# A change to a kernel

A Trainium2 kernel in raw Bass. Each change is traced through the code before it is run; then its result is given, and at the end why.

## The inputs

From the reference program:

~~~python
kernel_name = 'mk_macaron_d1_jaxref_r8_06abbe'
_drawn_inputs = setup_inputs
def setup_inputs(seed: int=0):
    np.random.seed(seed)
    _w = jnp.asarray
    def _L0_attn_setup():
        import jax, jax.numpy as jnp
        import numpy as np
        EMBED = 128
        HEADS = 16
        key = jax.random.key(seed)
        ks = jax.random.split(key, 6)
        N, S = (1, 512)
        half = EMBED // 2
        x = jax.random.normal(ks[0], (N, S, EMBED), dtype=jnp.float32)
        Wq = jax.random.normal(ks[1], (half, half), dtype=jnp.float32) * 0.02
        Wk = jax.random.normal(ks[2], (half, half), dtype=jnp.float32) * 0.02
        Wv = jax.random.normal(ks[3], (half, half), dtype=jnp.float32) * 0.02
        Wo = jax.random.normal(ks[4], (EMBED, half), dtype=jnp.float32) * 0.02
        bo = jnp.zeros((EMBED,), dtype=jnp.float32)
        return {'x': x, 'Wq': Wq, 'Wk': Wk, 'Wv': Wv, 'Wo': Wo, 'bo': bo}
    _L0_attn_in = _L0_attn_setup()
    def _L0_ffn_setup():
        import jax, jax.numpy as jnp
        import numpy as np
        E, TOP_K, D, H = (8, 2, 128, 256)
        B, S = (2, 256)
        key = jax.random.key(seed)
        ks = jax.random.split(key, 10)
        s = 0.02
        return {'x': jax.random.normal(ks[0], (B, S, D), dtype=jnp.float32), 'gate_w': jax.random.normal(ks[1], (E, D), dtype=jnp.float32) * s, 'gate_b': jnp.zeros((E,), dtype=jnp.float32), 'w0': jax.random.normal(ks[2], (E, H, D), dtype=jnp.float32) * s, 'b0': jnp.zeros((E, H), dtype=jnp.float32), 'w1': jax.random.normal(ks[3], (E, H, D), dtype=jnp.float32) * s, 'b1': jnp.zeros((E, H), dtype=jnp.float32), 'w2': jax.random.normal(ks[4], (E, D, H), dtype=jnp.float32) * s, 'b2': jnp.zeros((E, D), dtype=jnp.float32)}
    _L0_ffn_in = _L0_ffn_setup()
    _d = {'L0_attn_x': _L0_attn_in['x'], 'L0_attn_Wq': _L0_attn_in['Wq'], 'L0_attn_Wk': _L0_attn_in['Wk'], 'L0_attn_Wv': _L0_attn_in['Wv'], 'L0_attn_Wo': _L0_attn_in['Wo'], 'L0_attn_bo': _L0_attn_in['bo'], 'L0_ffn_gate_w': _L0_ffn_in['gate_w'], 'L0_ffn_gate_b': _L0_ffn_in['gate_b'], 'L0_ffn_w0': _L0_ffn_in['w0'], 'L0_ffn_b0': _L0_ffn_in['b0'], 'L0_ffn_w1': _L0_ffn_in['w1'], 'L0_ffn_b1': _L0_ffn_in['b1'], 'L0_ffn_w2': _L0_ffn_in['w2'], 'L0_ffn_b2': _L0_ffn_in['b2']}
    _x0 = _d['L0_attn_x']
    _d['L0_attn_x'] = jax.random.normal(jax.random.fold_in(jax.random.key(seed), 1), (16, 256, 128), dtype=_x0.dtype)
    del _x0
    return _d
def setup_inputs(seed=0):
    import zlib
    import numpy as np
    out = dict(_drawn_inputs(seed))
    spreads = {'L0_attn_bo': (0.0, 0.1),
     'L0_ffn_gate_b': (0.0, 0.1),
     'L0_ffn_b0': (0.0, 0.8),
     'L0_ffn_b1': (0.0, 0.8),
     'L0_ffn_b2': (0.0, 0.1)}
    factors = {'L0_attn_Wq': 8.0,
     'L0_attn_Wk': 8.0,
     'L0_attn_Wv': 8.0,
     'L0_attn_Wo': 8.0,
     'L0_ffn_w0': 8.0,
     'L0_ffn_w1': 8.0,
     'L0_ffn_w2': 7.903}
    for name, (base, spread) in spreads.items():
        noise = np.random.default_rng([zlib.crc32(name.encode()), seed]).standard_normal(out[name].shape)
        drawn = base * np.exp(spread * noise) if base else spread * noise
        out[name] = jnp.asarray(drawn.astype(out[name].dtype))
    for name, factor in factors.items():
        out[name] = (out[name] * factor).astype(out[name].dtype)
    return out
~~~

## The kernel

This version passes the check below. Parts that the changes do not touch are left out, as marked.

~~~python
from contextlib import ExitStack
import concourse.bass as bass
from concourse import mybir
ALU = mybir.AluOpType
ACT = mybir.ActivationFunctionType
AX = mybir.AxisListType
F32 = mybir.dt.float32
F32R = mybir.dt.float32r
BF16 = mybir.dt.bfloat16
U32 = mybir.dt.uint32
I32 = mybir.dt.int32
P = 128
NB, S = 16, 256
TOKENS = NB * S
TILES = TOKENS // P
E, HID = 8, 256
CH = HID // P
UNITS = E * CH
T = 512
TG = T // P
GROUPS = TOKENS // T
NH, DH, HALF = 16, 4, 64
EPS = 1e-5
SLOTS = 256
REGION = TOKENS + SLOTS
LISTED = (2 * TOKENS + E * (SLOTS - 1)) // SLOTS
SPARE = LISTED - 2 * TOKENS // SLOTS
ROWS = E * REGION + SPARE * SLOTS
# ... lines 29 to 35 stand in the diff
def macaron(nc, x, gate_wT, gate_b, w0T, b0T, w1T, b1T, w2T, b2, wqT, wkT, wvT, woT, bo, out):
# ... lines 37 to 44 stand in the diff
        xs = sb("x_tokens", [P, TILES, P])
        ident = sb("ident", [P, P])
        identb = sb("identb", [P, P], BF16)
        before = sb("before", [P, P], BF16)
        ones = sb("ones", [P, P], BF16)
        w_table = sb("w_table", [P, E, WCOLS], F32R)
        b_table = sb("b_table", [P, E, BCOLS])
        wqk_hi, wqk_lo = sb("wqk_hi", [P, P], F32R), sb("wqk_lo", [P, P], F32R)
        wv_hi, wv_lo = sb("wv_hi", [P, HALF], F32R), sb("wv_lo", [P, HALF], F32R)
        wo_hi, wo_lo = sb("wo_hi", [P, P], F32R), sb("wo_lo", [P, P], F32R)
# ... lines 55 to 70 stand in the diff
                  dict(w0=w0T, w1=w1T, w2=w2T, b2=b2, wq=wqT, wk=wkT, wv=wvT, wo=woT, bo=bo, gate_w=gate_wT,
# ... lines 72 to 78 stand in the diff
    def sb(n, shape, dt=F32):
        return c.enter_context(nc.sbuf_tensor(f"route_{n}", shape, dt))
    def sem(n):
# ... lines 82 to 88 stand in the diff
    diff, th = sb("diff", [P, TG]), sb("th", [P, TG])
    pick, prod = sb("pick", [P, GROUPS, 2, TG, E]), sb("prod", [P, 2, TG, E])
    hot = sb("hot", [P, TG, E], BF16)
    gained, run = sb("gained", [P, E]), sb("run", [P, 2, E], BF16)
    place = sb("place", [P, 2, TG])
    w12, rows = sb("w12", [P, 2, 2 * TILES]), sb("rows", [P, 2, 2 * TILES], U32)
    spare = sb("spare", [P, 2])
    over, blocks = sb("over", [P, E, LIMITS]), sb("blocks", [P, E])
# ... lines 97 to 101 left out
    y_at = sb("y_at", [P, 2, GROUPS, 2, TG], U32)
    listed, tail_row = sb("listed", [P, 2, 2], I32), sb("tail_row", [P, 2, E], I32)
    bn_done, stats_ready, vare_ready = sem("bn_done"), sem("stats_ready"), sem("vare_ready")
    rstd_done, xn_ready = sem("rstd_done"), sem("xn_ready")
    xT_ready, xhi_done, xsplit_ready = sem("xT_ready"), sem("xhi_done"), sem("xsplit_ready")
    logits_ready, pre_done, logits_done = sem("logits_ready"), sem("pre_done"), sem("logits_done")
    top_done, diff_ready, index_done, topf_done = sem("top_done"), sem("diff_ready"), sem("index_done"), sem("topf_done")
    tanh_ready, w12_done = sem("tanh_ready"), sem("w12_done")
    match_done, hot_ready, gained_done, run_ready = sem("match_done"), sem("hot_ready"), sem("gained_done"), sem("run_ready")
    pos_ready, prod_done, place_done, rows_ready = sem("pos_ready"), sem("prod_done"), sem("place_done"), sem("rows_ready")
# ... lines 112 to 122 stand in the diff
    def dve_stats(dve, g):
        wait(dve, rstd_done, g - 1)
        for t in range(TG):
            i = nc.vector.bn_stats(stats[:, t, :], xs[:, tile(g, t), :])
# ... lines 127 to 129 left out
        for t in range(TG):
            i = nc.vector.bn_aggr(mv[:, g % 2, t, :], stats[:, t, :])
        i.then_inc(stats_ready, 1)
        dve.wait_ge(stats_ready, g + 1)
        nc.vector.tensor_scalar(vare[:, g % 2], mv[:, g % 2, :, 1], EPS, None, ALU.add).then_inc(vare_ready, 1)
    def pool_rstd(pool, g):
        pool.wait_ge(vare_ready, g + 1)
        wait(pool, xn_ready, g - 1)
        nc.gpsimd.tensor_tensor(rstd[:, g % 2], vare[:, g % 2], const["neg_half"][:], ALU.pow).then_inc(rstd_done, 1)
    def dve_norm(dve, g):
        dve.wait_ge(rstd_done, g + 1)
# ... lines 141 to 154 stand in the diff
        wait(act, logits_ready, g)
        nc.scalar.activation(x_hi[:], ps[:, bank(g), :], ACT.Copy).then_inc(xhi_done, 1)
    def dve_lo(dve, g):
        dve.wait_ge(xhi_done, g + 1)
        nc.vector.tensor_tensor(x_lo[:], ps[:, bank(g), :], x_hi[:].bitcast(F32), ALU.subtract).then_inc(xsplit_ready, 1)
    def pe_logits(pe, g):
        pe.wait_ge(xsplit_ready, g + 1)
        for t in range(TG):
            o = ps[:, bank(g), t * 2 * E:(t + 1) * 2 * E]
            pe.matmul(o, x_hi[:, t * P:(t + 1) * P], const["gw_hl"][:], start=True, stop=False)
            mm = pe.matmul(o, x_lo[:, t * P:(t + 1) * P], const["gw_h0"][:], start=False, stop=True)
        mm.then_inc(logits_ready, 1)
    def dve_top(dve, g):
        dve.wait_ge(logits_ready, g + 1)
        two = ps[:, bank(g), 0:TG * 2 * E].rearrange("p (t n e) -> p t n e", n=2, e=E)
        nc.vector.tensor_tensor(pre[:], two[:, :, 1], const["gb"][:].unsqueeze(1).broadcast_to([P, TG, E]),
                                ALU.add).then_inc(pre_done, 1)
        dve.wait_ge(pre_done, g + 1)
        nc.vector.tensor_tensor(logits[:], two[:, :, 0], pre[:], ALU.add).then_inc(logits_done, 1)
# ... lines 174 to 185 left out
        nc.vector.tensor_copy(top_f[:], top_i[:, :, 0:2]).then_inc(topf_done, 1)
# ... lines 187 to 190 left out
    def dve_weights(dve, g):
        dve.wait_ge(tanh_ready, g + 1)
        cols = slice(g * TG, (g + 1) * TG)
        nc.vector.tensor_scalar(w12[:, 0, cols], th[:], 0.25, 0.25, ALU.mult, ALU.add)
# ... lines 195 to 200 stand in the diff
        dve.wait_ge(match_done, g + 1)
        wait(dve, pos_ready, g)
        nc.vector.tensor_tensor(hot[:], pick[:, g % GROUPS, 0], pick[:, g % GROUPS, 1], ALU.add).then_inc(hot_ready, 1)
        dve.wait_ge(hot_ready, g + 1)
        nc.vector.tensor_reduce(gained[:], hot[:].rearrange("p t e -> p e t"), AX.X, ALU.add).then_inc(gained_done, 1)
        dve.wait_ge(gained_done, g + 1)
        nc.vector.tensor_tensor(run[:, (g + 1) % 2], run[:, g % 2], gained[:], ALU.add).then_inc(run_ready, 1)
    def pe_positions(pe, g):
        pe.wait_ge(hot_ready, g + 1)
        pe.wait_ge(run_ready, g + g // GROUPS + 1)
        o = ps[:, bank(g), 64:64 + TG * E]
        if g % GROUPS == GROUPS - 1:
            pe.wait_ge(run_ready, g + g // GROUPS + 2)
            pe.matmul(ps[:, bank(g), 96:96 + E], const["ones"][:], run[:, GROUPS % 2], start=True, stop=True)
        pe.matmul(o, const["before"][:], hot[:].rearrange("p t e -> p (t e)"), start=True, stop=False)
        for t in range(TG - 1):
            pe.matmul(o[:, (t + 1) * E:], const["ones"][:], hot[:, t].unsqueeze(1).broadcast_to([P, TG - 1 - t, E]),
                      start=False, stop=False)
        mm = pe.matmul(o, const["ones"][:], run[:, g % 2].unsqueeze(1).broadcast_to([P, TG, E]), start=False, stop=True)
        mm.then_inc(pos_ready, 1)
    def dve_positions(dve, g):
        dve.wait_ge(pos_ready, g + 1)
        o = ps[:, bank(g), 64:64 + TG * E].rearrange("p (t e) -> p t e", e=E)
        nc.vector.tensor_tensor(prod[:], pick[:, g % GROUPS], o.unsqueeze(1).broadcast_to([P, 2, TG, E]), ALU.mult).then_inc(prod_done, 1)
        dve.wait_ge(prod_done, g + 1)
        nc.vector.tensor_reduce(place[:], prod[:], AX.X, ALU.add).then_inc(place_done, 1)
        dve.wait_ge(place_done, g + 1)
        nc.vector.scalar_tensor_tensor(out=rows[:, :, g * TG:(g + 1) * TG], in0=top_f[:].rearrange("p t r -> p r t"),
# ... lines 229 to 234 stand in the diff
                nc.gpsimd.indirect_dma_start(out=x_rows[:, :], out_offset=to, in_=xn[:, g % RX, t, :],
                                             in_offset=None).then_inc(sent[g % RX], 16)
    def all_sent(eng, turn):
        for i in range(RX):
            eng.wait_ge(sent[i], 16 * 2 * TG * len(range(i, GROUPS * (turn + 1), RX)))
    def dve_list(dve, turn):
        last = GROUPS * (turn + 1) - 1
        dve.wait_ge(pos_ready, last + 1)
        total, done = ps[:, bank(last), 96:96 + E], 11 * turn
        nc.vector.tensor_tensor(tail_row[:, turn], total, const["base"], ALU.add).then_inc(list_ready, 1)
        nc.vector.tensor_tensor(over[:], total.unsqueeze(2).broadcast_to([P, E, LIMITS]),
                                const["limit"].unsqueeze(1).broadcast_to([P, E, LIMITS]), ALU.is_gt).then_inc(list_step, 1)
        dve.wait_ge(list_step, done + 1)
        nc.vector.tensor_reduce(blocks[:], over[:], AX.X, ALU.add).then_inc(list_step, 1)
        dve.wait_ge(list_step, done + 2)
        nc.vector.tensor_tensor(summed[:], blocks[:].unsqueeze(1).broadcast_to([P, E, E]),
                                const["upto"].rearrange("p (a b) -> p a b", b=E), ALU.mult).then_inc(list_step, 1)
        nc.vector.tensor_scalar(skip[:], blocks[:], -float(SLOTS), float(REGION), ALU.mult, ALU.add).then_inc(list_step, 1)
# ... lines 253 to 261 left out
        nc.vector.tensor_scalar(listed[:, turn, 1:2], expert[:], float(E - 1), None, ALU.min).then_inc(list_ready, 1)
        dve.wait_ge(list_step, done + 9)
        nc.vector.tensor_tensor(listed[:, turn, 0:1], start[:], const["first_row"], ALU.add).then_inc(list_ready, 1)
        nc.vector.scalar_tensor_tensor(out=closed[:], in0=ends[:], scalar=-float(SLOTS), in1=const["base"],
                                       op0=ALU.mult, op1=ALU.add).then_inc(list_step, 1)
        dve.wait_ge(list_step, done + 10)
        nc.vector.scalar_tensor_tensor(out=gap[:], in0=blocks[:], scalar=float(SLOTS), in1=closed[:],
                                       op0=ALU.mult, op1=ALU.add).then_inc(list_step, 1)
    def dve_find(dve, turn):
        dve.wait_ge(list_step, 11 * (turn + 1))
        nc.vector.tensor_tensor(gaps[:], pick[:].rearrange("p g r t e -> p (g r t) e"),
                                gap[:].unsqueeze(1).broadcast_to([P, GROUPS * 2 * TG, E]), ALU.mult).then_inc(find_step, 1)
        dve.wait_ge(find_step, 2 * turn + 1)
        nc.vector.tensor_reduce(moved[:], gaps[:], AX.X, ALU.add).then_inc(find_step, 1)
        dve.wait_ge(find_step, 2 * turn + 2)
        own = rows[:, :, turn * TILES:(turn + 1) * TILES].rearrange("p r (g t) -> p g r t", t=TG)
        nc.vector.tensor_tensor(y_at[:, turn], own, moved[:].rearrange("p (g r t) -> p g r t", r=2, t=TG),
                                ALU.subtract).then_inc(found, 1)
# ... lines 280 to 298 stand in the diff
    yT_ready, rows_done = sem("yT_ready"), sem("rows_done")
    m = {}
# ... lines 301 to 307 stand in the diff
        sb("x_lo", [P, 2, SLOTS], F32R)
        sb("silu", [P, 2, CH, SLOTS])
        sb("act", [P, 2, CH, SLOTS])
        sb("act_hi", [P, AR, CH, SLOTS], F32R)
# ... lines 312 to 329 stand in the diff
            wait(pe, free, CH * (j - 1))
            for k in range(CH):
                o = ps[:, bank, k * SLOTS:(k + 1) * SLOTS]
                pe.matmul(o, w[:, w_hi + k * P:w_hi + (k + 1) * P], hi, start=True, stop=False)
                pe.matmul(o, w[:, w_hi + k * P:w_hi + (k + 1) * P], lo, start=False, stop=False)
                mm = pe.matmul(o, w[:, w_lo + k * P:w_lo + (k + 1) * P], hi, start=False, stop=True)
            mm.then_inc(ready, 1)
    def pe_second(pe, j):
        pe.wait_ge(hi_done, j + 1)
        wait(pe, y_copied, j)
        w, o = m["w"][:, j % WR], ps[:, Y, 0:SLOTS]
        for k in range(CH):
# ... lines 342 to 345 left out
        for k in range(CH):
            mm = pe.matmul(o, w[:, W2H + k * P:W2H + (k + 1) * P], m["act_lo"][:, j % AR, k], start=False, stop=(k == CH - 1))
        mm.then_inc(y_ready, 1)
    def pe_rows(pe, j):
        pe.wait_ge(y_copied, j + 1)
        wait(pe, rows_done, j)
        for i in range(2):
            mm = pe.transpose(ps[:, YT, i * P:(i + 1) * P], m["y"][:, j % 2, i * P:(i + 1) * P], const["ident"][:])
        mm.then_inc(yT_ready, 1)
    def pe(pe, turn):
        js, own = steps(turn, AHEAD, ROW_LAG)
# ... lines 357 to 365 left out
    def act_silu(act, j, k):
        act.wait_ge(h1_ready, j + 1)
        wait(act, act_done, CH * (j - 1))
        nc.scalar.activation(m["silu"][:, j % 2, k], ps[:, H1[j % 2], k * SLOTS:(k + 1) * SLOTS], ACT.Silu,
                             bias=m["b"][:, j % WR, B1 + k:B1 + k + 1]).then_inc(silu_done, 1)
    def act_xhi(act, j):
        act.wait_ge(xT_ready, j + 1)
        wait(act, h0_ready, j - 1)
        nc.scalar.activation(m["x_hi"][:, j % 2, :], ps[:, XT, 0:SLOTS], ACT.Copy).then_inc(xhi_done, 1)
    def act_hi(act, j):
        act.wait_ge(act_done, CH * (j + 1))
        wait(act, y_ready, j - AR + 1)
        nc.scalar.activation(m["act_hi"][:, j % AR].rearrange("p k t -> p (k t)"),
                             m["act"][:, j % 2].rearrange("p k t -> p (k t)"), ACT.Copy).then_inc(hi_done, 1)
    def act_y(act, j):
        act.wait_ge(y_ready, j + 1)
        wait(act, yT_ready, j - 1)
        nc.scalar.activation(m["y"][:, j % 2, :], ps[:, Y, 0:SLOTS], ACT.Identity,
# ... lines 384 to 390 stand in the diff
            if j + AHEAD in own:
                act_xhi(act, j + AHEAD)
            if j in own:
                act_hi(act, j)
            if j - Y_LAG in own:
                act_y(act, j - Y_LAG)
    def dve_act(dve, j, k):
        dve.wait_ge(h0_ready, j + 1)
        dve.wait_ge(silu_done, CH * j + k + 1)
        wait(dve, lo_done, j - 1)
        nc.vector.scalar_tensor_tensor(out=m["act"][:, j % 2, k], in0=ps[:, H0[j % 2], k * SLOTS:(k + 1) * SLOTS],
                                       scalar=m["b"][:, j % WR, B0 + k:B0 + k + 1], in1=m["silu"][:, j % 2, k],
                                       op0=ALU.add, op1=ALU.mult).then_inc(act_done, 1)
    def dve_xlo(dve, j):
        dve.wait_ge(xhi_done, j + 1)
        nc.vector.tensor_tensor(m["x_lo"][:, j % 2, :], ps[:, XT, 0:SLOTS], m["x_hi"][:, j % 2, :].bitcast(F32),
                                ALU.subtract).then_inc(xlo_done, 1)
    def dve_lo(dve, j):
        dve.wait_ge(hi_done, j + 1)
        wait(dve, y_ready, j - AR + 1)
        nc.vector.tensor_tensor(m["act_lo"][:, j % AR], m["act"][:, j % 2], m["act_hi"][:, j % AR].bitcast(F32),
# ... lines 412 to 422 stand in the diff
            if j + AHEAD in own:
# ... lines 424 to 464 stand in the diff
    HG = NH // NJ
    KP, KM = 24, 27
    SCALE = float(P // NH) ** -0.5
    UR = NH
    SBK, O, MISC_A, MISC_B = (3, 4), 5, 6, 7
    SA = (0, 1) * 8
    def sb(n, shape, dt=F32):
        return c.enter_context(nc.sbuf_tensor(f"attn_{n}", shape, dt))
    def sem(n):
        return c.enter_context(nc.semaphore(f"attn_{n}"))
    YG = 4
    qa, ka, va = [], [], []
    ones_rows = sb("ones_rows", [3, S], BF16)
    stats, mv = sb("stats", [P, 2, 6]), sb("mv", [P, 2, 2])
    vare, rstd = sb("vare", [P, 2]), sb("rstd", [P, 2])
    xn = sb("xn", [P, 2, 2, HALF])
# ... lines 481 to 489 left out
    xT_ready, xhi_done, xT_split = sem("xT_ready"), sem("xhi_done"), sem("xT_split")
# ... lines 491 to 499 left out
    y_ready, x_updated, bias_added = sem("y_ready"), sem("x_updated"), sem("bias_added")
    gathered, scaled = [sem(f"gathered{i}") for i in range(YG)], sem("scaled")
    summed, combined = sem("summed"), sem("combined")
    def first(v, n=1):
# ... lines 504 to 511 left out
    def misc_uses(s, bank):
        uses = []
        for name in ("project", "xT", "otok0") if bank == MISC_A else ("mT", "otok1", "oTs", "out"):
            b = s + BATCH[name]
            semaphore = dict(project=rem_done, xT=xT_split, otok0=norm_done, mT=mT_copied, otok1=norm_done,
# ... lines 517 to 520 left out
    def misc_free(eng, b, bank, name):
        s = b - BATCH[name]
        before = misc_uses(s - 1, bank)
        uses = before + misc_uses(s, bank)
        at = len(before) + [u[0] for u in misc_uses(s, bank)].index(name)
        if at:
            _, _, semaphore, value = uses[at - 1]
# ... lines 528 to 532 left out
    def pe_cols(pe, b, sl, h):
# ... lines 534 to 538 left out
        for kc in range(2):
            mm = pe.matmul(ps[:, SBK[h % 2], kc * S:(kc + 1) * S], ka[sl][:, h, kc * P:(kc + 1) * P],
# ... lines 541 to 592 left out
    MISC_OTOK = (MISC_A, MISC_B)
# ... lines 594 to 920 left out
        rows = kq_dram[b].rearrange("a i (d h) t -> (a i d) (h t)", d=DH)
# ... lines 922 to 975 left out
    def run():
        nonlocal yg, pt, nm, nmr, mp, mT, oT, rsum, otok, osp, oTs
        with ExitStack() as late:
            def sb(n, shape, dt=F32):
                return late.enter_context(nc.sbuf_tensor(f"attn_{n}", shape, dt))
# ... lines 981 to 1017 left out
            def _(dve):
# ... lines 1019 to 1021 left out
                route["dve_norm"](dve, LAST)
# ... lines 1023 to 1029 left out
            def _(sp):
                sp_before(sp)
                for s in range(NB + 3):
                    sp_step(sp, s, s % 4)
    return dict(run=run)
# ... lines 1035 to 1041 stand in the diff
            return late.enter_context(nc.sbuf_tensor(f"first_{name}", shape, dt))
        def sem(name):
            return c.enter_context(nc.semaphore(f"first_{name}"))
        staged = sb("staged", [P, 3, E * HID])
# ... lines 1046 to 1049 left out
        blocks["allocate"](late, 0)
# ... lines 1051 to 1053 left out
        const_made, ident_step, before_step, iota_made = sem("const_made"), sem("ident_step"), sem("before_step"), sem("iota_made")
        empty_made, gate_hi, gate_split, numbers_done = sem("empty_made"), sem("gate_hi"), sem("gate_split"), sem("numbers_done")
        copies_done, upto_done, zeros_made, zeros_out = sem("copies_done"), sem("upto_done"), sem("zeros_made"), sem("zeros_out")
        hi_done, lo_done, b_copied = sem("hi_done"), sem("lo_done"), sem("b_copied")
        parts = []
        for i in range(6):
            w, half = divmod(i, 2)
            es = slice(half * PIECE, (half + 1) * PIECE)
# ... lines 1062 to 1094 left out
        def _(act):
# ... lines 1096 to 1111 left out
            for i, at in ((0, B0), (1, B1)):
                nc.scalar.activation(b_table[:, :, at:at + CH], staged_b[:, i].rearrange("p (e k) -> p e k", k=CH),
                                     ACT.Copy).then_inc(b_copied, 1)
            blocks["act"](act, 0)
        @block.gpsimd
        def _(pool):
            nc.gpsimd.memset(ident[:], 0.0).then_inc(ident_step, 1)
            nc.gpsimd.memset(before_f[:], 1.0).then_inc(before_step, 1)
            pool.wait_ge(ident_step, 1)
            nc.gpsimd.affine_select(out=ident[:], in_=ident[:], compare_op=ALU.not_equal, fill=1.0, base=0,
                                    pattern=[[-1, P]], channel_multiplier=1).then_inc(ident_step, 1)
            pool.wait_ge(const_made, 2)
            route["pool_rstd"](pool, 0)
            pool.wait_ge(before_step, 1)
            nc.gpsimd.affine_select(out=before_f[:], in_=before_f[:], compare_op=ALU.is_gt, fill=0.0, base=0,
                                    pattern=[[1, P]], channel_multiplier=-1).then_inc(before_step, 1)
            for cols, pattern, step in ((slice(0, 8), [[1, E]], 0), (slice(8, 24), [[SLOTS, LIMITS]], 0),
# ... lines 1129 to 1134 stand in the diff
                if g + 2 < GROUPS:
                    route["pool_rstd"](pool, g + 2)
                route["pool_send"](pool, g, range(TG // 2, TG))
# ... lines 1138 to 1149 stand in the diff
            route["dve_stats"](dve, 0)
            route["dve_norm"](dve, 0)
            dve.wait_ge(gate_hi, 3)
            nc.vector.tensor_tensor(gw_hl[:, E:2 * E], staged_gw[:], gw_hl[:, 0:E].bitcast(F32),
                                    ALU.subtract).then_inc(gate_split, 1)
# ... lines 1155 to 1161 stand in the diff
            dve.wait_ge(const_made, 2)
            nc.vector.tensor_copy(const["ones"][:], ones_f[:]).then_inc(copies_done, 1)
            dve.wait_ge(ident_step, 2)
# ... lines 1165 to 1170 stand in the diff
                if g + 2 < GROUPS:
                    dve.wait_ge(x_loaded[g + 2], 16)
                    route["dve_stats"](dve, g + 2)
# ... lines 1174 to 1176 left out
                route["dve_positions"](dve, g)
                if g + 2 < GROUPS:
                    route["dve_norm"](dve, g + 2)
# ... lines 1180 to 1186 stand in the diff
            route["dve_find"](dve, 0)
            blocks["dve"](dve, 0)
        @block.sync
        def _(sp):
            for g in range(1, GROUPS):
                sp.dma_start(x_group(g), x_dram[:, 2 * g:2 * g + 2]).then_inc(x_loaded[g], 16)
            for i in range(6):
                w, half = divmod(i, 2)
                cols = slice(half * PIECE * HID, (half + 1) * PIECE * HID)
                sp.dma_start(staged[:, w, cols], dram[("w1", "w0", "w2")[w]][:, cols]).then_inc(w_loaded[i], 16)
            for i, name in enumerate(("b0", "b1")):
                sp.dma_start(staged_b[:, i], dram[name]).then_inc(b_loaded, 16)
            with nc.allow_non_contiguous_dma("one element a partition"):
                sp.dma_start(b_table[:, :, B2:B2 + 1], dram["b2"].rearrange("e (d o) -> d e o", o=1)).then_inc(b_loaded, 16)
            sp.dma_start(bo_sb[:], dram["bo"].partition_broadcast(P)).then_inc(attn_loaded, 16)
            for dst, name in ((wqk_f[0:HALF, 0:HALF], "wk"), (wqk_f[HALF:P, 0:HALF], "wk"),
                              (wqk_f[0:HALF, HALF:P], "wq"), (wqk_f[HALF:P, HALF:P], "wq"),
                              (wv_f[0:HALF, :], "wv"), (wv_f[HALF:P, :], "wv"),
# ... lines 1205 to 1221 stand in the diff
        blocks["allocate"](late, 1)
        block = late.enter_context(nc.Block())
        @block.tensor
        def _(pe):
            blocks["pe"](pe, 1)
        @block.scalar
        def _(act):
# ... lines 1229 to 1260 stand in the diff
            sp.wait_ge(stored, 16 * NB)
def kernel(L0_attn_x, L0_attn_Wq, L0_attn_Wk, L0_attn_Wv, L0_attn_Wo, L0_attn_bo, L0_ffn_gate_w,
           L0_ffn_gate_b, L0_ffn_w0, L0_ffn_b0, L0_ffn_w1, L0_ffn_b1, L0_ffn_w2, L0_ffn_b2):
# ... lines 1264 to 1269 left out
    def head_minor(w):
        return np32(w).reshape(NH, DH, HALF).transpose(1, 0, 2).reshape(HALF, HALF)
# ... lines 1272 to 1294 left out
~~~

## The check

Each version is built for the chip and then run in the instruction-level simulator with its race detector on. The run must end, and the outputs must be finite and agree with the reference within bounds. A version can fail by a data race, a semaphore race, a deadlock, NaN or inf, wrong values, a read of memory that it has not written, or a refusal by the build. The simulator fills memory that was never written with NaN and refuses most reads of bytes that still belong to an earlier tile.

## Change 1, to the kernel above

~~~diff
--- before.py
+++ after.py
@@ -29,7 +29,9 @@
 LIMITS = TOKENS // SLOTS
 W1H, W1L, W0H, W0L, W2H, W2L = (i * HID for i in range(6))
 WCOLS = 6 * HID
-B1, B0, B2, BCOLS = 0, CH, 2 * CH, 2 * CH + 1
+B1, B0, B2, BE, BCOLS = 0, CH, 2 * CH, 2 * CH + 1, 2 * CH + 2
+FIRST, TWICE, XCOLS = P, P + 1, P + 2
+DUMP = 2 * SLOTS
 def wait(eng, sem, value):
     if value > 0:
         eng.wait_ge(sem, value)
@@ -37,8 +39,9 @@
     x_dram = x.rearrange("b (p j) d -> p b j d", j=2)
     out_dram = out.rearrange("b (p j) d -> p b j d", j=2)
     kq_dram = nc.dram_tensor("kq_pieces", [NB, 4, 2, HALF, S], BF16)
-    x_rows = nc.dram_tensor("x_rows", [ROWS, P], F32)
+    x_rows = nc.dram_tensor("x_rows", [ROWS, XCOLS], F32)
     y_rows = nc.dram_tensor("y_rows", [LISTED * SLOTS, P], F32)
+    y_tokens = nc.dram_tensor("y_tokens", [2 * TOKENS + DUMP, P], F32)
     with ExitStack() as ctx:
         def sb(name, shape, dt=F32):
             return ctx.enter_context(nc.sbuf_tensor(name, shape, dt))
@@ -55,16 +58,16 @@
         gw_hl, gw_h0 = sb("gate_w_hi_lo", [P, 2 * E], F32R), sb("gate_w_hi_0", [P, 2 * E], F32R)
         gb = sb("gate_b_sb", [P, E])
         bo_sb = sb("bo_sb", [P, P])
-        numbers_i = sb("numbers_i", [P, 98], I32)
-        numbers = sb("numbers", [P, 98])
-        zeros = sb("zeros", [P, 2 * P])
+        numbers_i = sb("numbers_i", [P, 132], I32)
+        numbers = sb("numbers", [P, 132])
+        no_rows = sb("no_rows", [P, 2, XCOLS])
         neg_half = sb("neg_half", [P, TG])
         ps = ctx.enter_context(nc.psum_tensor("ps", [P, 8, T], F32))
-        const = dict(ident=ident, before=before, ones=ones, gw_hl=gw_hl, gw_h0=gw_h0, gb=gb, neg_half=neg_half, zeros=zeros, iota=numbers[:, 0:E], limit=numbers[:, 8:8 + LIMITS],
+        const = dict(ident=ident, before=before, ones=ones, gw_hl=gw_hl, gw_h0=gw_h0, gb=gb, neg_half=neg_half, no_rows=no_rows, iota=numbers[:, 0:E], limit=numbers[:, 8:8 + LIMITS],
                      base=numbers[:, 24:24 + E], upto=numbers[:, 32:96], block=numbers[:, 96:97],
-                     first_row=numbers[:, 97:98])
+                     first_row=numbers[:, 97:98], twice=numbers[:, 98:98 + TILES], dumped=numbers[:, 130:132])
         route = router(nc, ctx, xs, const, ps, x_rows)
-        blocks = experts(nc, ctx, route, const, w_table, b_table, ps, x_rows, y_rows)
+        blocks = experts(nc, ctx, route, const, w_table, b_table, ps, x_rows, y_rows, y_tokens)
         attn = attention(nc, ctx, xs, ident, identb, wqk_hi, wqk_lo, wv_hi, wv_lo, wo_hi, wo_lo, bo_sb,
                          neg_half, kq_dram, ps, route, blocks, y_rows)
         first_ffn(nc, ctx, xs, x_dram, const, numbers_i, numbers, identb, w_table, b_table,
@@ -72,7 +75,7 @@
                        gate_b=gate_b, b0=b0T, b1=b1T),
                   (wqk_hi, wqk_lo, wv_hi, wv_lo, wo_hi, wo_lo, bo_sb), x_rows, kq_dram, route, blocks)
         attn["run"]()
-        second_ffn(nc, ctx, xs, out_dram, y_rows, route, blocks)
+        second_ffn(nc, ctx, xs, out_dram, y_tokens, route, blocks)
 def router(nc, c, xs, const, ps, x_rows):
     BANKS = ((6, 7), (2,))
     RX = 4
@@ -82,7 +85,7 @@
         return c.enter_context(nc.semaphore(f"route_{n}"))
     stats, mv = sb("stats", [P, TG, 6]), sb("mv", [P, 2, TG, 2])
     vare, rstd = sb("vare", [P, 2, TG]), sb("rstd", [P, 2, TG])
-    xn = sb("xn", [P, RX, TG, P])
+    xn = sb("xn", [P, RX, TG, XCOLS])
     x_hi, x_lo = sb("x_hi", [P, T], F32R), sb("x_lo", [P, T], F32R)
     pre, logits, top = sb("pre", [P, TG, E]), sb("logits", [P, TG, E]), sb("top", [P, TG, E])
     top_i, top_f = sb("top_i", [P, TG, E], U32), sb("top_f", [P, TG, 2])
@@ -112,11 +115,14 @@
     sent = [sem(f"sent{i}") for i in range(RX)]
     list_step, list_ready = sem("list_step"), sem("list_ready")
     find_step, found = sem("find_step"), sem("found")
+    marked, marks_blank = sem("marked"), sem("marks_blank")
     def bank(g):
         banks = BANKS[g // GROUPS]
         return banks[g % len(banks)]
     def tile(g, t):
         return g % GROUPS * TG + t
+    def blank(eng):
+        eng.memset(xn[:, :, :, FIRST:XCOLS], 0.0).then_inc(marks_blank, 1)
     def begin(dve, turn):
         wait(dve, pos_ready, GROUPS * turn)
         nc.vector.memset(run[:, 0, :], 0.0).then_inc(run_ready, 1)
@@ -141,14 +147,14 @@
         wait(dve, xT_ready, g - RX + 1)
         wait(dve, sent[g % RX], 16 * 2 * TG * (g // RX))
         for t in range(TG):
-            i = nc.vector.tensor_scalar(xn[:, g % RX, t, :], xs[:, tile(g, t), :], mv[:, g % 2, t, 0:1],
+            i = nc.vector.tensor_scalar(xn[:, g % RX, t, 0:P], xs[:, tile(g, t), :], mv[:, g % 2, t, 0:1],
                                         rstd[:, g % 2, t:t + 1], ALU.subtract, ALU.mult)
         i.then_inc(xn_ready, 1)
     def pe_transpose(pe, g):
         pe.wait_ge(xn_ready, g + 1)
         wait(pe, prod_done, g - len(BANKS[g // GROUPS]) + 1)
         for t in range(TG):
-            mm = pe.transpose(ps[:, bank(g), t * P:(t + 1) * P], xn[:, g % RX, t, :], const["ident"][:])
+            mm = pe.transpose(ps[:, bank(g), t * P:(t + 1) * P], xn[:, g % RX, t, 0:P], const["ident"][:])
         mm.then_inc(xT_ready, 1)
     def act_hi(act, g):
         act.wait_ge(xT_ready, g + 1)
@@ -195,6 +201,11 @@
         nc.vector.tensor_scalar(w12[:, 1, cols], th[:], -0.25, 0.25, ALU.mult, ALU.add).then_inc(w12_done, 1)
     def dve_pick(dve, g):
         dve.wait_ge(topf_done, g + 1)
+        if g >= GROUPS:
+            marks = xn[:, g % RX, :, FIRST:XCOLS]
+            first = g % GROUPS * TG
+            nc.vector.tensor_copy(marks[:, :, 0:1], top_f[:, :, 0:1]).then_inc(marked, 1)
+            nc.vector.tensor_copy(marks[:, :, 1:2], const["twice"][:, first:first + TG].unsqueeze(2)).then_inc(marked, 1)
         choice = top_f[:].rearrange("p t r -> p r t").unsqueeze(3).broadcast_to([P, 2, TG, E])
         nc.vector.tensor_tensor(pick[:, g % GROUPS], const["iota"].unsqueeze(1).unsqueeze(1).broadcast_to([P, 2, TG, E]), choice,
                                 ALU.is_equal).then_inc(match_done, 1)
@@ -229,6 +240,9 @@
                                        scalar=float(REGION), in1=place[:], op0=ALU.mult, op1=ALU.add).then_inc(rows_ready, 1)
     def pool_send(pool, g, ts=range(TG)):
         pool.wait_ge(rows_ready, g + 1)
+        if g < RX:
+            pool.wait_ge(marks_blank, 1)
+        wait(pool, marked, 2 * (g - GROUPS + 1))
         for t in ts:
             for r in range(2):
                 to = bass.IndirectOffsetOnAxis(ap=rows[:, r, g * TG + t:g * TG + t + 1], axis=0)
@@ -280,19 +294,23 @@
     def y_offset(turn, tile, r):
         g, t = divmod(tile, TG)
         return bass.IndirectOffsetOnAxis(ap=y_at[:, turn, g, r, t:t + 1], axis=0)
-    return dict(begin=begin, pool_rstd=pool_rstd, dve_stats=dve_stats, dve_norm=dve_norm, pe_transpose=pe_transpose,
+    return dict(begin=begin, blank=blank, pool_rstd=pool_rstd, dve_stats=dve_stats, dve_norm=dve_norm, pe_transpose=pe_transpose,
                 act_hi=act_hi, dve_lo=dve_lo, pe_logits=pe_logits, dve_top=dve_top, act_tanh=act_tanh,
                 dve_weights=dve_weights, dve_pick=dve_pick, pe_positions=pe_positions, dve_positions=dve_positions,
                 pool_send=pool_send, dve_list=dve_list, dve_find=dve_find, found=found, y_offset=y_offset, all_sent=all_sent, list_ready=list_ready, listed=listed,
                 tail_row=tail_row, w12=w12)
-def experts(nc, c, route, const, w_table, b_table, ps, x_rows, y_rows):
+def experts(nc, c, route, const, w_table, b_table, ps, x_rows, y_rows, y_tokens):
     XR, WR, AR, YR = 4, 4, 3, 3
+    IR = 6
+    W_AHEAD, AT_ONCE = 2, 13
     H1, H0, XT, Y, YT = (0, 1), (2, 3), 4, 5, 6
     AHEAD, Y_LAG, ROW_LAG = 2, 2, 3
     def sem(n):
         return c.enter_context(nc.semaphore(f"experts_{n}"))
     tails = sem("tails")
     x_in, y_out = [sem(f"x_in{i}") for i in range(XR)], [sem(f"y_out{i}") for i in range(YR)]
+    y_sent = [sem(f"y_sent{i}") for i in range(YR)]
+    w0_ready, w2_ready, to_ready = sem("w0_ready"), sem("w2_ready"), sem("to_ready")
     w_ready, xT_ready, xhi_done, xlo_done = sem("w_ready"), sem("xT_ready"), sem("xhi_done"), sem("xlo_done")
     h1_ready, h0_ready, silu_done, act_done = sem("h1_ready"), sem("h0_ready"), sem("silu_done"), sem("act_done")
     hi_done, lo_done, y_ready, y_copied = sem("hi_done"), sem("lo_done"), sem("y_ready"), sem("y_copied")
@@ -301,7 +319,7 @@
     def allocate(late, turn):
         def sb(n, shape, dt=F32):
             m[n] = late.enter_context(nc.sbuf_tensor(f"experts{turn}_{n}", shape, dt))
-        sb("x", [P, XR, 2, P])
+        sb("x", [P, XR, 2, XCOLS])
         sb("w", [P, WR, WCOLS], F32R)
         sb("b", [P, WR, BCOLS])
         sb("x_hi", [P, 2, SLOTS], F32R)
@@ -312,18 +330,27 @@
         sb("act_lo", [P, AR, CH, SLOTS], F32R)
         sb("y", [P, 2, SLOTS])
         sb("y_tokens", [P, YR, 2, P])
+        if turn:
+            m["to"] = late.enter_context(nc.sbuf_tensor("experts1_to", [P, IR, 2], U32))
     def steps(turn, before, after):
         own = range(turn * LISTED, (turn + 1) * LISTED)
         return range(own.start - before, own.stop + after), own
+    def wait_out(eng, j):
+        first = len(range(j % YR, LISTED, YR))
+        uses = j // YR + 1
+        wait(eng, y_out[j % YR], 16 * min(uses, first))
+        wait(eng, y_sent[j % YR], 32 * (uses - first))
     def pe_x(pe, j):
         pe.wait_ge(x_in[j % XR], 16 * (j // XR + 1))
         wait(pe, xlo_done, j)
         for i in range(2):
-            mm = pe.transpose(ps[:, XT, i * P:(i + 1) * P], m["x"][:, j % XR, i, :], const["ident"][:])
+            mm = pe.transpose(ps[:, XT, i * P:(i + 1) * P], m["x"][:, j % XR, i, 0:P], const["ident"][:])
         mm.then_inc(xT_ready, 1)
     def pe_first(pe, j):
         pe.wait_ge(xlo_done, j + 1)
         pe.wait_ge(w_ready, 2 * (j + 1))
+        wait(pe, w0_ready, j - LISTED + 1)
+        wait(pe, w2_ready, j - LISTED + 1)
         w, hi, lo = m["w"][:, j % WR], m["x_hi"][:, j % 2, :], m["x_lo"][:, j % 2, :]
         for bank, w_hi, w_lo, ready, free in ((H1[j % 2], W1H, W1L, h1_ready, silu_done),
                                               (H0[j % 2], W0H, W0L, h0_ready, act_done)):
@@ -384,7 +411,15 @@
                              bias=m["b"][:, j % WR, B2:B2 + 1]).then_inc(y_copied, 1)
     def act(act, turn):
         js, own = steps(turn, AHEAD, Y_LAG)
+        if turn:
+            act.wait_ge(route["list_ready"], 6)
+        es = {}
         for j in js:
+            n = j + W_AHEAD
+            if turn and n in own:
+                if n not in es:
+                    es = {i: expert_of(act, i) for i in own[n - own.start:n - own.start + AT_ONCE]}
+                act_w2(act, n, es[n])
             if j in own:
                 for k in range(CH):
                     act_silu(act, j, k)
@@ -412,11 +447,25 @@
                                 ALU.subtract).then_inc(lo_done, 1)
     def dve_rows(dve, j):
         dve.wait_ge(yT_ready, j + 1)
-        wait(dve, y_out[j % YR], 16 * (j // YR))
+        wait_out(dve, j - YR)
         nc.vector.tensor_copy(m["y_tokens"][:, j % YR], ps[:, YT, 0:SLOTS].rearrange("p (i d) -> p i d", d=P)).then_inc(rows_done, 1)
+    def dve_to(dve, j):
+        dve.wait_ge(x_in[j % XR], 16 * (j // XR + 1))
+        dve.wait_ge(w_ready, 2 * (j + 1))
+        wait_out(dve, j - IR)
+        marks = m["x"][:, j % XR, :, FIRST:XCOLS]
+        nc.vector.scalar_tensor_tensor(out=m["to"][:, j % IR, :].unsqueeze(2), in0=marks[:, :, 0:1],
+                                       scalar=m["b"][:, j % WR, BE:BE + 1], in1=marks[:, :, 1:2],
+                                       op0=ALU.not_equal, op1=ALU.add).then_inc(to_ready, 1)
     def dve(dve, turn):
         js, own = steps(turn, AHEAD, ROW_LAG)
+        es = {}
         for j in js:
+            n = j + W_AHEAD
+            if turn and n in own:
+                if n not in es:
+                    es = {i: expert_of(dve, i) for i in own[n - own.start:n - own.start + AT_ONCE]}
+                dve_w0(dve, n, es[n])
             if j in own:
                 for k in range(CH):
                     dve_act(dve, j, k)
@@ -424,41 +473,82 @@
                 dve_xlo(dve, j + AHEAD)
             if j - ROW_LAG in own:
                 dve_rows(dve, j - ROW_LAG)
+            if turn and j in own:
+                dve_to(dve, j)
             if j in own:
                 dve_lo(dve, j)
-    def pool(pool, turn):
-        pool.wait_ge(route["list_ready"], 3 * (turn + 1))
-        js, own = steps(turn, 0, 0)
-        for j in js:
-            i = j - own.start
-            e = pool.value_load(route["listed"][i:i + 1, turn, 1:2], min_val=0, max_val=E - 1)
+    def pool_weights(pool):
+        pool.wait_ge(route["list_ready"], 3)
+        for j in range(LISTED):
+            e = pool.value_load(route["listed"][j:j + 1, 0, 1:2], min_val=0, max_val=E - 1)
             wait(pool, y_copied, j - WR + 1)
             nc.gpsimd.tensor_copy(m["w"][:, j % WR], w_table[:, bass.ds(e, 1), :].rearrange("p a w -> p (a w)")).then_inc(w_ready, 1)
             nc.gpsimd.tensor_copy(m["b"][:, j % WR], b_table[:, bass.ds(e, 1), :].rearrange("p a w -> p (a w)")).then_inc(w_ready, 1)
-    def sp(sp, turn):
+    def expert_of(eng, j):
+        return eng.value_load(route["listed"][j - LISTED:j - LISTED + 1, 1, 1:2], min_val=0, max_val=E - 1)
+    def part(j, e, at):
+        cols = slice(at, at + 2 * HID)
+        return m["w"][:, j % WR, cols], w_table[:, bass.ds(e, 1), cols].rearrange("p a w -> p (a w)")
+    def pool_w1(pool, j):
+        e = expert_of(pool, j)
+        wait(pool, y_copied, j - WR + 1)
+        wait(pool, to_ready, j - WR - LISTED + 1)
+        nc.gpsimd.tensor_copy(*part(j, e, W1H)).then_inc(w_ready, 1)
+        nc.gpsimd.tensor_copy(m["b"][:, j % WR], b_table[:, bass.ds(e, 1), :].rearrange("p a w -> p (a w)")).then_inc(w_ready, 1)
+    def act_w2(act, j, e):
+        wait(act, y_ready, j - WR + 1)
+        nc.scalar.activation(*part(j, e, W2H), ACT.Copy).then_inc(w2_ready, 1)
+    def dve_w0(dve, j, e):
+        wait(dve, h0_ready, j - WR + 1)
+        nc.vector.tensor_copy(*part(j, e, W0H)).then_inc(w0_ready, 1)
+    def pool_scatter(pool):
+        pool.wait_ge(route["list_ready"], 6)
+        for j in range(LISTED, LISTED + WR - 1):
+            pool_w1(pool, j)
+        for j in range(LISTED, 2 * LISTED):
+            if j + WR - 1 < 2 * LISTED:
+                pool_w1(pool, j + WR - 1)
+            pool.wait_ge(rows_done, j + 1)
+            pool.wait_ge(to_ready, j - LISTED + 1)
+            for i in range(2):
+                to = bass.IndirectOffsetOnAxis(ap=m["to"][:, j % IR, i:i + 1], axis=0)
+                nc.gpsimd.indirect_dma_start(out=y_tokens[:, :], out_offset=to, in_=m["y_tokens"][:, j % YR, i, :],
+                                             in_offset=None).then_inc(y_sent[j % YR], 16)
+    def sp_list(sp, turn):
         sp.wait_ge(route["list_ready"], 3 * turn + 1)
         for e in range(E):
             at = sp.value_load(route["tail_row"][0:1, turn, e:e + 1], min_val=0, max_val=e * REGION + TOKENS)
-            sp.dma_start(x_rows[bass.ds(at, SLOTS), :].rearrange("(p i) d -> p (i d)", i=2), const["zeros"][:]).then_inc(tails, 16)
+            sp.dma_start(x_rows[bass.ds(at, SLOTS), :].rearrange("(p i) d -> p i d", i=2), const["no_rows"][:]).then_inc(tails, 16)
         sp.wait_ge(route["list_ready"], 3 * (turn + 1))
         route["all_sent"](sp, turn)
         sp.wait_ge(tails, 16 * E * (turn + 1))
-        js, own = steps(turn, XR, ROW_LAG)
+    def sp_x(sp, j):
+        turn, i = divmod(j, LISTED)
+        at = sp.value_load(route["listed"][i:i + 1, turn, 0:1], min_val=0, max_val=ROWS - SLOTS)
+        wait(sp, xT_ready, j - XR + 1)
+        wait(sp, to_ready, j - XR - LISTED + 1)
+        sp.dma_start(m["x"][:, j % XR], x_rows[bass.ds(at, SLOTS), :].rearrange("(p i) d -> p i d", i=2)).then_inc(x_in[j % XR], 16)
+    def sp_first(sp):
+        sp_list(sp, 0)
+        js, own = steps(0, XR, ROW_LAG)
         for j in js:
-            n = j + XR
-            if n in own:
-                at = sp.value_load(route["listed"][n - own.start:n - own.start + 1, turn, 0:1], min_val=0, max_val=ROWS - SLOTS)
-                wait(sp, xT_ready, n - XR + 1)
-                sp.dma_start(m["x"][:, n % XR], x_rows[bass.ds(at, SLOTS), :].rearrange("(p i) d -> p i d", i=2)).then_inc(x_in[n % XR], 16)
+            if j + XR in own:
+                sp_x(sp, j + XR)
             n = j - ROW_LAG
             if n in own:
                 sp.wait_ge(rows_done, n + 1)
-                i = n - own.start
-                sp.dma_start(y_rows[i * SLOTS:(i + 1) * SLOTS, :].rearrange("(p i) d -> p i d", i=2), m["y_tokens"][:, n % YR]).then_inc(y_out[n % YR], 16)
+                sp.dma_start(y_rows[n * SLOTS:(n + 1) * SLOTS, :].rearrange("(p i) d -> p i d", i=2), m["y_tokens"][:, n % YR]).then_inc(y_out[n % YR], 16)
+    def sp_second(sp):
+        sp_list(sp, 1)
+        js, own = steps(1, XR, 0)
+        for j in js:
+            if j + XR in own:
+                sp_x(sp, j + XR)
     def all_out(eng, turn):
-        for i in range(YR):
-            eng.wait_ge(y_out[i], 16 * len(range(i, LISTED * (turn + 1), YR)))
-    return dict(allocate=allocate, pe=pe, act=act, dve=dve, pool=pool, sp=sp, all_out=all_out)
+        for j in range(LISTED * (turn + 1) - YR, LISTED * (turn + 1)):
+            wait_out(eng, j)
+    return dict(allocate=allocate, pe=pe, act=act, dve=dve, pool_weights=pool_weights, pool_scatter=pool_scatter,
+                sp_first=sp_first, sp_second=sp_second, all_out=all_out)
 def attention(nc, c, xs, ident, identb, wqk_hi, wqk_lo, wv_hi, wv_lo, wo_hi, wo_lo, bo_sb,
               neg_half, kq_dram, ps, route, blocks, y_rows):
     NJ = 4
@@ -1035,7 +1125,7 @@
 def first_ffn(nc, c, xs, x_dram, const, numbers_i, numbers, identb, w_table, b_table, dram, attn_weights, x_rows,
               kq_dram, route, blocks):
     wqk_hi, wqk_lo, wv_hi, wv_lo, wo_hi, wo_lo, bo_sb = attn_weights
-    ident, gw_hl, gw_h0, zeros = const["ident"], const["gw_hl"], const["gw_h0"], const["zeros"]
+    ident, gw_hl, gw_h0, no_rows = const["ident"], const["gw_hl"], const["gw_h0"], const["no_rows"]
     PIECE = E // 2
     with ExitStack() as late:
         def sb(name, shape, dt=F32):
@@ -1129,6 +1219,8 @@
                                         (slice(24, 32), [[REGION, E]], 0), (slice(32, 96), [[1, E], [-1, E]], 0),
                                         (slice(96, 97), [[0, 1]], 1), (slice(97, 98), [[0, 1]], SLOTS)):
                 nc.gpsimd.iota(numbers_i[:, cols], pattern=pattern, base=0, channel_multiplier=step).then_inc(iota_made, 1)
+            nc.gpsimd.iota(numbers_i[:, 98:98 + TILES], pattern=[[2 * S, NB], [2, 2]], base=0, channel_multiplier=4).then_inc(iota_made, 1)
+            nc.gpsimd.iota(numbers_i[:, 130:132], pattern=[[2, 2]], base=2 * TOKENS, channel_multiplier=4).then_inc(iota_made, 1)
             route["pool_rstd"](pool, 1)
             for g in range(GROUPS):
                 route["pool_send"](pool, g, range(TG // 2))
@@ -1138,12 +1230,14 @@
             pool.wait_ge(lo_done, len(parts))
             pool.wait_ge(b_copied, 2)
             pool.wait_ge(b_loaded, 48)
-            blocks["pool"](pool, 0)
+            pool.wait_ge(upto_done, 3)
+            blocks["pool_weights"](pool)
         @block.vector
         def _(dve):
             nc.vector.memset(const["neg_half"][:], -0.5).then_inc(const_made, 1)
             nc.vector.memset(empty[:], 0.0).then_inc(empty_made, 1)
-            nc.vector.memset(zeros[:], 0.0).then_inc(zeros_made, 1)
+            nc.vector.memset(no_rows[:], 0.0).then_inc(zeros_made, 1)
+            route["blank"](dve)
             nc.vector.memset(ones_f[:], 1.0).then_inc(const_made, 1)
             dve.wait_ge(x_loaded[0], 16)
             route["begin"](dve, 0)
@@ -1155,7 +1249,7 @@
             dve.wait_ge(x_loaded[1], 16)
             route["dve_stats"](dve, 1)
             route["dve_lo"](dve, 0)
-            dve.wait_ge(iota_made, 6)
+            dve.wait_ge(iota_made, 8)
             nc.vector.tensor_copy(numbers[:], numbers_i[:]).then_inc(numbers_done, 1)
             dve.wait_ge(before_step, 2)
             nc.vector.tensor_copy(const["before"][:], before_f[:]).then_inc(copies_done, 1)
@@ -1165,6 +1259,9 @@
             nc.vector.tensor_copy(identb[:], ident[:]).then_inc(copies_done, 1)
             dve.wait_ge(numbers_done, 1)
             nc.vector.tensor_scalar(const["upto"], const["upto"], 0.0, None, ALU.is_ge).then_inc(upto_done, 1)
+            dve.wait_ge(zeros_out, 16 * NB)
+            nc.vector.tensor_copy(no_rows[:, :, TWICE:XCOLS], const["dumped"].unsqueeze(2)).then_inc(upto_done, 1)
+            nc.vector.tensor_copy(b_table[:, :, BE:BE + 1], const["iota"].unsqueeze(2)).then_inc(upto_done, 1)
             route["dve_norm"](dve, 1)
             for g in range(GROUPS):
                 route["dve_top"](dve, g)
@@ -1180,7 +1277,7 @@
                 route["dve_weights"](dve, g)
                 for i in split(g) if 0 < g < GROUPS - 1 else ():
                     dve_split(dve, i)
-            dve.wait_ge(upto_done, 1)
+            dve.wait_ge(upto_done, 3)
             route["dve_list"](dve, 0)
             for i in split(GROUPS - 1):
                 dve_split(dve, i)
@@ -1205,17 +1302,18 @@
                               (wo_f[0:HALF, :], "wo"), (wo_f[HALF:P, :], "wo")):
                 sp.dma_start(dst, dram[name]).then_inc(attn_loaded, 16)
             sp.wait_ge(zeros_made, 1)
-            sp.dma_start(x_rows[E * REGION:ROWS, :].rearrange("(s p i) d -> p s (i d)", p=P, i=2),
-                         zeros[:].unsqueeze(1).broadcast_to([P, SPARE, 2 * P])).then_inc(zeros_out, 16)
             for b in range(NB):
                 sp.dma_start(kq_dram[b, 3, 0, 0:3 * NH].rearrange("(n i) t -> n (i t)", i=2),
-                             zeros[0:3 * NH // 2, :].bitcast(BF16)).then_inc(zeros_out, 16)
+                             no_rows[0:3 * NH // 2].rearrange("p i d -> p (i d)")[:, 0:2 * P].bitcast(BF16)).then_inc(zeros_out, 16)
+            sp.wait_ge(upto_done, 3)
+            sp.dma_start(x_rows[E * REGION:ROWS, :].rearrange("(s p i) d -> p s (i d)", p=P, i=2),
+                         no_rows[:].rearrange("p i d -> p (i d)").unsqueeze(1).broadcast_to([P, SPARE, 2 * XCOLS])).then_inc(zeros_out, 16)
             sp.wait_ge(zeros_out, 16 * (NB + 1))
-            blocks["sp"](sp, 0)
-def second_ffn(nc, c, xs, out_dram, y_rows, route, blocks):
+            blocks["sp_first"](sp)
+def second_ffn(nc, c, xs, out_dram, y_tokens, route, blocks):
     with ExitStack() as late:
-        y = late.enter_context(nc.sbuf_tensor("second_y", [P, TILES, 2, P], F32))
-        gathered = [c.enter_context(nc.semaphore(f"second_gathered{g}")) for g in range(GROUPS)]
+        y = late.enter_context(nc.sbuf_tensor("second_y", [P, NB, 2, 2, P], F32))
+        y_in = [c.enter_context(nc.semaphore(f"second_y_in{i}")) for i in range(4)]
         half_done = c.enter_context(nc.semaphore("second_half_done"))
         x_done = c.enter_context(nc.semaphore("second_x_done"))
         stored = c.enter_context(nc.semaphore("second_stored"))
@@ -1229,32 +1327,28 @@
             blocks["act"](act, 1)
         @block.gpsimd
         def _(pool):
-            blocks["pool"](pool, 1)
-            blocks["all_out"](pool, 1)
-            pool.wait_ge(route["found"], 2)
-            for b in range(NB):
-                for t in range(2):
-                    for r in range(2):
-                        tile = 2 * b + t
-                        nc.gpsimd.indirect_dma_start(out=y[:, tile, r, :], out_offset=None, in_=y_rows[:, :],
-                                                     in_offset=route["y_offset"](1, tile, r)).then_inc(gathered[b // 2], 16)
+            blocks["pool_scatter"](pool)
         @block.vector
         def _(dve):
-            route["dve_find"](dve, 1)
             blocks["dve"](dve, 1)
             for b in range(NB):
-                dve.wait_ge(gathered[b // 2], 16 * 8)
+                dve.wait_ge(y_in[b // 4], 16 * 4)
                 for r, done in ((0, half_done), (1, x_done)):
-                    for tile in (2 * b, 2 * b + 1):
-                        i = nc.vector.scalar_tensor_tensor(out=xs[:, tile, :], in0=y[:, tile, r, :],
-                                                           scalar=route["w12"][:, r, TILES + tile:TILES + tile + 1], in1=xs[:, tile, :],
-                                                           op0=ALU.mult, op1=ALU.add)
+                    for t in range(2):
+                        tile = 2 * b + t
+                        i = nc.vector.scalar_tensor_tensor(out=xs[:, tile, :], in0=y[:, b, t, r, :],
+                                                           scalar=route["w12"][:, r, TILES + tile:TILES + tile + 1],
+                                                           in1=xs[:, tile, :], op0=ALU.mult, op1=ALU.add)
                     i.then_inc(done, 1)
                     if r == 0:
                         dve.wait_ge(half_done, b + 1)
         @block.sync
         def _(sp):
-            blocks["sp"](sp, 1)
+            blocks["sp_second"](sp)
+            blocks["all_out"](sp, 1)
+            for b in range(NB):
+                rows = y_tokens[b * 2 * S:(b + 1) * 2 * S, :].rearrange("(p i) d -> p (i d)", i=4)
+                sp.dma_start(y[:, b].rearrange("p t r d -> p (t r d)"), rows).then_inc(y_in[b // 4], 16)
             for b in range(NB):
                 sp.wait_ge(x_done, b + 1)
                 sp.dma_start(out_dram[:, b], xs[:, 2 * b:2 * b + 2, :]).then_inc(stored, 16)
~~~

### Trace

1. Hunks in order.
- Constants: `BE` and `BCOLS` 6, `FIRST`/`TWICE` 128/129, `XCOLS` 130, `DUMP` 512.
- DRAM: `x_rows` 130 wide; new `y_tokens` of 8704 rows.
- SBUF: `numbers` 132 wide; `no_rows` replaces `zeros`.
- Router: `xn` 130 wide; semaphores `marked`, `marks_blank`; marks written in `dve_pick`; `pool_send` waits.
- Experts: `y_sent`, `w0_ready`, `w2_ready`, `to_ready`; tile `to`; `wait_out`; turn 1 weights copied by Pool, ACT and DVE; scatter from Pool; SP split into two forms.
- First FFN: two iotas, `blank`, `no_rows` and `BE` writes, kq zeros before the spare rows.
- Second FFN: `dve_find(1)` and the gathers removed; plain loads through `y_in`.

2. Numbers. Six iotas in the loop plus two give 8, matching `iota_made, 8`. Columns 98..129 and 130..131 complete 132, so the copy reads nothing unwritten. `twice` is 512b+4p+2j, twice the token b*256+2p+j; `dumped` is 8192+4p+2i.

3. Is `no_rows` changed while the kq DMAs read it? Its 260 columns are zeroed before `zeros_made`; kq takes 256 fp32 on 24 partitions, or 512 bf16. DVE waits `zeros_out` 256, exactly the 16 kq DMAs. The seventeenth DMA waits `upto_done` 3, which DVE raises only afterwards. SP's visible earlier work needs nothing from that DVE point, so no cycle forms.

4. `BE` holds the expert number, written before `upto_done` reaches 3. Pool waits for 3 before copying `b_table`, so all six columns have a writer.

5. Marks. In turn 0 `blank` zeroes them for all four slots, and `pool_send` waits `marks_blank` for g 0..3; later sends are behind those on Pool. For g=8, `dve_norm(8)` waits `sent[0]` at 16*8*2=256, the sends of g=0 and 4, before `dve_pick(8)` rewrites marks. Pool waits `marked` 2; for g=15, 16. `top_f` is ready by `topf_done`. The marks copies precede the pick operation whose `match_done` DVE waits.

6. Row numbers. `dve_to` gives (first != e)+twice: 2*token for the first choice and 2*token+1 for the second. All 8192 rows are written once. Padding reaches at most 8192+508+2+1=8703, the last row. The final load takes 512 rows per b, four per partition as t then r, which agrees with `y[:, b, t, r, :]` and `w12[:, r]`.

7. `wait_out` counts. LISTED is 10232//256=39, so each `y_out` gets 13 uses. `dve_rows(0)` calls it with -3: uses 0, no wait. `dve_rows(42)` calls it with 39: uses 14, `y_out` 208 and `y_sent` 32. For 77, uses 26 and `y_sent` 416. Each use makes two scatters of 16, so the sums agree. `dve_to(45)` waits for scatter 39 before reusing `to` slot 3.

8. Weight slots. W1 is columns 0..511, W0 512..1023, W2 1024..1535. Before n=43 enters slot 3 (last held by 39): Pool waits `y_copied` 40 and `to_ready` 1; ACT waits `y_ready` 40; DVE waits `h0_ready` 40. Each covers the last reader. `pe_first` waits all three counters. The x slot also waits `to_ready`, so the marks survive until `dve_to` reads them.

9. Does turn 1 stall? Pool's `pool_w1(43)` follows scatter 39, which needs `rows_done` 40, so `pe_rows(39)` has to come before `pe_first(43)` on the PE. DVE gives `dve_rows(39)` at trip 42, before `dve_act(43)`. The PE loop (lines 357 to 365) is left out. If `pe_first` ran for j+1 ahead of `pe_rows(j-3)` in the same trip, a cycle would close; the printed lines do not show it. ACT and DVE otherwise agree: at trip 41 `act_w2(43)` needs `pe_second(39)`, whose `act_hi` was at trip 39. The last trips add no weights.

10. `value_load` on DVE in turn 1 has no `list_ready` wait, and `dve_find(1)` with its wait on `list_step` 22 is gone. `dve_list` itself waits `list_step` done+10, raised by an instruction issued after both writes of `listed`, and DVE is strict FIFO. ACT waits for 6 explicitly. The attention lines that place `dve_list(1)` are left out.

11. Operands. The scatters move SBUF to DRAM from the Pool queue. The DVE and ACT weight copies are SBUF to SBUF in F32R. `dve_to` takes a `[P, 1]` scalar column. `second_y` stays 32768 bytes a partition; growth elsewhere is under 1 KiB.

12. Dump rows. Within one scatter, 4p+2i is distinct per partition. Across scatters, do two spare blocks write the same rows? Their first mark is 0 and e is 7, so both write 8192+4p+2i+1. Scatter j+1 waits `rows_done`, whose `wait_out` reaches only j-2, so scatters j and j+1 are unordered. The Trainium skill, on DMA, says two DMAs through one engine are not ordered. The overlap is real, but no output load reads rows 8192 and above. Whether a detector reports it depends on how it treats scattered DRAM rows. The earlier scatters into `x_rows` are concurrent too, but with distinct rows, so they do not settle this.

13. Final loads. SP waits all `y_sent` totals through `all_out`, then loads; DVE waits 64 on `y_in[b // 4]`, four loads of 16. No partial count is used.

14. Weighing. Indices, counts and slot reuse close. Two risks remain: the unordered writes to dump rows, possibly a reported race, and the hidden PE order, possibly a deadlock. The riskiest new access is the scatter into `y_tokens`; for real rows it is closed by unique indices and `wait_out`. The likelier forecast is a pass, with a race next.

Verdict before the run: it passes the check (chance of passing: 62 in 100).

### Result

The version failed with a data race.

~~~text
RaceCondition: Single-core race (core 0)
WRITE(y_tokens) without proper synchronization with prior op WRITE(y_tokens) that updates experts_y_sent0 to 384, but this WRITE only waited on experts_y_sent0 >= 352. Both are SDMA packets (numbered per (queue, engine) ring, over the whole run, in the order their producers registered them): prior is packet #259 on SWDGE queue 0 (qPoolDynamic) engine 5; current is packet #262 on SWDGE queue 0 (qPoolDynamic) engine 3: different SDMA engines of one queue, and nothing but a waited semaphore orders packets across engines. Remedy: wait the earlier DMA's semaphore before issuing the later one, or ke [cut]
Prior Instruction I-15932 :  PL DMACopy out=[dt.float32@y_tokens_set:[[128, 8704], [1, 128]]] in=[dt.float32@experts1_y_tokens_set+128:[[768, 128], [1, 128]], dt.uint32@experts1_to_set+1:[[12, 128], [1, 1]], R[Pool_last_index_15930]] queue=qPoolDynamic mode=Copy oob_is_err=True cce_op=AluOpType.bypass single_packet=False ant_dge_precooked=False  update:S[experts_y_sent0]+=16
Current Instruction I-15995 :  PL DMACopy out=[dt.float32@y_tokens_set:[[128, 8704], [1, 128]]] in=[dt.float32@experts1_y_tokens_set+512:[[768, 128], [1, 128]], dt.uint32@experts1_to_set+4:[[12, 128], [1, 1]], R[Pool_last_index_15993]] queue=qPoolDynamic mode=Copy oob_is_err=True cce_op=AluOpType.bypass single_packet=False ant_dge_precooked=False  update:S[experts_y_sent2]+=16
~~~

## Trying a fix

Step 12 found this unordered dump-row overlap. Prior `experts_y_sent0` 384 is j=72, i=1; current +512 and +4 are j=74, i=0; 352 covers j=69. Odd-filled last blocks shift partitions too. `pool_scatter` needs the preceding block's completion; the cut remedy is not relied on.

~~~diff
--- before.py
+++ after.py
@@ -511,4 +511,5 @@
             pool.wait_ge(rows_done, j + 1)
             pool.wait_ge(to_ready, j - LISTED + 1)
+            wait_out(pool, j - 1)
             for i in range(2):
                 to = bass.IndirectOffsetOnAxis(ap=m["to"][:, j % IR, i:i + 1], axis=0)
~~~

Each block's two scatters now follow the full count of the previous block, and so of all earlier ones. Within one block the padding numbers are distinct. At j=39 the call waits for `y_out[2]` at 208, raised in turn 0; later it waits only for Pool's own scatters, so no cycle forms. The trace had reached j=74, which makes the hidden PE order unlikely to stall. A fault in the final loads could still show. Chance of passing: 88 in 100.

The patched version passed the check.

The pass confirms that ordering the blocks' scatters removes the reported race; the patched version was not run on a chip. It adds more order than needed: blocks of real rows share no row, yet their scatters no longer overlap. Separate dump rows, made where `dumped` and `dve_to` form them, would keep that overlap. "waits only for Pool's own scatters" is false: `wait_out` also waits for `y_out`, already met. It was the run that had reached j=74.

## Why change 1 failed

The Trainium skill's page on DMA gives the rule: nothing orders DMAs across engines, and a dependent DMA needs the earlier one's completion semaphore. Before the change, each block was stored to its own `y_rows` range, so no two blocks of one turn wrote one row.

By the code, only the checker objects: the final loads stop at row 8191, so either order on a chip leaves the output unchanged (not run).

The trace in hindsight. Step 12 found the cause: shared dump rows and scatters left unordered by "whose `wait_out` reaches only j-2". It then set it aside with "Whether a detector reports it depends on how it treats scattered DRAM rows", and step 14 forecast a pass. That assumed unread rows might be excused, though the check names a data race with no exception for DRAM or for bytes nobody reads, and the run reported one on `y_tokens`.

Step 12 was also narrow. It named only j with j+1 and only two spare blocks at equal i. With `YR` 3, j and j+2 are unordered too, which is the reported pair. Real experts' tails share the same marks, shifted by their counts, as `tail_row` and the `no_rows` store show; so a tail of experts 1 to 7 can meet a spare block or another such tail. Expert 0's padding takes the even dump rows, because its first mark 0 equals e, and meets none of them.

Step 14 ranked the unordered writes beside the hidden PE order of step 9. The patched version leaves that order alone and does not deadlock. The recounted numbers of steps 2, 6, 7 and 8 hold.

To carry over. When padding rows are redirected to a shared dump area by scatter DMAs, check that scatters in flight together cannot name the same dump row, across all pairs the slot waits leave open; rows that are never read still count as a race for this checker.
